# A change to a kernel

A Trainium2 kernel in raw Bass. Each change is traced through the code before it is run; then its result is given, and at the end why.

## The inputs

From the reference program:

~~~python
kernel_name = 'mk_audio_tower_d2_tok_audfeat768_r4_24239d'
~~~

The reference program's inputs, by name, type and shape:

~~~text
x: float32 [4, 64, 750]
L0_tok_w_t3: float32 [1, 4, 3]
L0_tok_b_t3: float32 [1]
L0_tok_w_c3: float32 [1, 4, 3]
L0_tok_b_c3: float32 [1]
L0_tok_w_t5: float32 [1, 4, 5]
L0_tok_b_t5: float32 [1]
L0_tok_w_c5: float32 [1, 4, 5]
L0_tok_b_c5: float32 [1]
L0_tok_w_t7: float32 [1, 4, 7]
L0_tok_b_t7: float32 [1]
L0_tok_w_c7: float32 [1, 4, 7]
L0_tok_b_c7: float32 [1]
L0_attn_Wq: float32 [192, 192]
L0_attn_Wk: float32 [192, 192]
L0_attn_Wv: float32 [192, 192]
L0_attn_Wo: float32 [192, 192]
L0_ffn_norm_w: float32 [192]
L0_ffn_router_w: float32 [8, 192]
L0_ffn_gate_w: float32 [8, 384, 192]
L0_ffn_up_w: float32 [8, 384, 192]
L0_ffn_down_w: float32 [8, 192, 384]
L1_attn_wq: float32 [192, 768]
L1_attn_wk: float32 [192, 768]
L1_attn_wv: float32 [192, 768]
L1_attn_wproj: float32 [768, 192]
L1_attn_bproj: float32 [192]
L1_attn_rk_v: float32 [30, 64]
L1_attn_rk_h: float32 [30, 64]
L1_attn_rv_v: float32 [30, 64]
L1_attn_rv_h: float32 [30, 64]
L1_ffn_Ws: float32 [192, 8]
L1_ffn_bs: float32 [8]
L1_ffn_W1: float32 [8, 192, 768]
L1_ffn_b1: float32 [8, 768]
L1_ffn_W2: float32 [8, 768, 192]
L1_ffn_b2: float32 [8, 192]
~~~

## The kernel

This version passes the check below. Parts that the changes do not touch are left out, as marked.

~~~python
import itertools
import numpy as np
import concourse.bass as bass
from concourse import mybir
from contextlib import ExitStack
F32 = mybir.dt.float32
F32R = mybir.dt.float32r
I32 = mybir.dt.int32
U32 = mybir.dt.uint32
ALU = mybir.AluOpType
ACT = mybir.ActivationFunctionType
AX = mybir.AxisListType
B, D, L = 4, 64, 750
KS = (3, 5, 7)
E = len(KS) * D
CH, P = 6, 125
NT = B * CH
# ... lines 18 to 59 left out
    for k, width in enumerate(KS):
# ... lines 61 to 65 left out
class Chain:
    def __init__(self, eng, sem):
        self.eng, self.sem, self.n = eng, sem, 0
    def __call__(self, ins):
        self.n += 1
        ins.then_inc(self.sem, 1)
        self.eng.wait_ge(self.sem, self.n)
class Stage:
    def __init__(self, nc):
        self.nc, self.stack, self.all = nc, ExitStack(), []
    def enter_context(self, semaphore):
        self.all.append(self.stack.enter_context(semaphore))
        return self.all[-1]
    def close(self):
        with self.nc.Block() as block:
            @block.gpsimd
            def _(pool):
# ... lines 83 to 85 left out
def token_mixer_and_attention(nc, keep, A, h, ident, W4):
    ctx = ExitStack()
    with ctx:
        def sb(name, shape, dt=F32):
            return ctx.enter_context(nc.sbuf_tensor(name, shape, dt))
        def sem(name):
            return keep.enter_context(nc.semaphore(name))
        xd = sb("xd", [D, B, L])
        xT = sb("xT", [P, CH, B, D])
# ... lines 95 to 128 left out
        ones = sb("ones", [128, L])
        S = sb("S", [128, L])
# ... lines 131 to 150 left out
        s_x, s_w, s_cst = sem("s_x"), sem("s_w"), sem("s_cst")
        s_id = sem("s_id")
        s_a, s_v, s_g = sem("s_a"), sem("s_v"), sem("s_g")
        s_xt, s_xtc = sem("s_xt"), sem("s_xtc")
        s_mean, s_var = sem("s_mean"), sem("s_var")
        s_std, s_sd = sem("s_std"), sem("s_sd")
        s_stat, s_statT, s_pool = sem("s_stat"), sem("s_statT"), sem("s_pool")
        s_conv, s_wgt, s_rows, s_rowc = sem("s_conv"), sem("s_wgt"), sem("s_rows"), sem("s_rowc")
        s_bm, s_usq, s_v0, s_phi, s_phiT, s_phic, s_S = (sem(n) for n in (
            "s_bm", "s_usq", "s_v0", "s_phi", "s_phiT", "s_phic", "s_S"))
        s_basis, s_qk, s_Mx, s_xy = (sem(n) for n in ("s_basis", "s_qk", "s_Mx", "s_xy"))
        s_vps, s_T3, s_C, s_Cc = sem("s_vps"), sem("s_T3"), sem("s_C"), sem("s_Cc")
        s_G, s_Gc, s_F = sem("s_G"), sem("s_Gc"), sem("s_F")
        s_u0, s_u0c = sem("s_u0"), sem("s_u0c")
        s_raw, s_w4hi, s_w4lo, s_w4 = sem("s_raw"), sem("s_w4hi"), sem("s_w4lo"), sem("s_w4")
        s_y, s_yn, s_yt, s_ytc, s_o, s_h = (sem(n) for n in ("s_y", "s_yn", "s_yt", "s_ytc", "s_o", "s_h"))
        block = ctx.enter_context(nc.Block())
        @block.sync
        def _(sp):
            for b in range(B):
                sp.dma_start(xd[:, b, :], A["x"][b]).then_inc(s_x, 16)
            sp.dma_start(wt[:], A["wt"]).then_inc(s_w, 16)
            sp.dma_start(wc[:], A["wc"]).then_inc(s_w, 16)
            sp.dma_start(sel[:], A["sel"]).then_inc(s_w, 16)
            sp.dma_start(selxy[:], A["selxy"]).then_inc(s_w, 16)
            sp.dma_start(merge[:], A["merge"]).then_inc(s_w, 16)
            sp.dma_start(one9[:], A["one9"]).then_inc(s_w, 16)
            sp.dma_start(wo[:], A["Wo0T"].rearrange("(k f) e -> f k e", f=96)).then_inc(s_w, 16)
            sp.wait_ge(s_g, 2)
            for to, k in ((wqk[:, 0], "Wq0T"), (wqk[:, 1], "Wk0T"), (wv, "Wv0T")):
                sp.dma_start(to[:, 0, :], A[k][0:128, :]).then_inc(s_w, 16)
                sp.dma_start(to[0:D, 1, :], A[k][128:E, :]).then_inc(s_w, 16)
            for j, k in enumerate("qkv"):
                sp.dma_start(raw[:, j, 0, :], A["a1_w" + k][0:128, :]).then_inc(s_raw, 16)
                for z in range(2):
                    sp.dma_start(raw[64 * z:64 * z + 64, j, 1, :], A["a1_w" + k][128:E, :]).then_inc(s_raw, 16)
            sp.wait_ge(s_x, 64)
            sp.wait_ge(s_w, 208)
# ... lines 189 to 193 left out
        def _(pool):
            pool.memset(ident[:], 0.0).then_inc(s_g, 1)
# ... lines 196 to 214 left out
            pool.memset(basis[:, 2, :, 1:3], -1.0).then_inc(s_cst, 1)
            pool.wait_ge(s_cst, 1)
            pool.memset(w4[64:128, :, 3, :].bitcast(F32), 0.0).then_inc(s_cst, 1)
            pool.wait_ge(s_cst, 2)
# ... lines 219 to 227 left out
        def _(pe):
# ... lines 229 to 241 left out
            nc.tensor.transpose(ps[5][0:17, 0:D], statC[:], ident[0:D, 0:D]).then_inc(s_statT, 1)
            pe.wait_ge(s_w, 208)
# ... lines 244 to 264 left out
            pe.wait_ge(s_cst, 1)
# ... lines 266 to 324 left out
            for t in range(NT + 2):
                if t < NT:
# ... lines 327 to 329 left out
                    nc.tensor.matmul(ps[t % 2][0:P, 0:E + H0], Ft[:, b, c * P:(c + 1) * P], C[:, b, :],
                                     start=True, stop=True).then_inc(s_y, 1)
# ... lines 332 to 350 left out
        def _(act):
            link = Chain(act, s_a)
            for g in range(3):
                act.wait_ge(s_xt, g + 1)
                nc.scalar.activation(xT[:].rearrange("p c b d -> p (c b d)")[:, g * 512:(g + 1) * 512],
                                     ps[g][0:P, :], ACT.Copy).then_inc(s_xtc, 1)
# ... lines 357 to 360 left out
            act.wait_ge(s_cst, 1)
# ... lines 362 to 368 left out
            nc.scalar.activation(poolC[:, 3:3 + D], ps[5][0:17, 0:D], ACT.Copy).then_inc(s_pool, 1)
# ... lines 370 to 373 left out
            for j in range(3):
                nc.scalar.activation(w4[:, j, 0:4:2, :], raw[:, j], ACT.Copy).then_inc(s_w4hi, 1)
# ... lines 376 to 379 left out
            nc.scalar.activation(phiT[:, 4 * P:L], ps[1][:, 0:2 * P], ACT.Copy).then_inc(s_phic, 1)
            act.wait_ge(s_u0, 1)
            nc.scalar.activation(u0row[:, 0:2, :].rearrange("p b e -> p (b e)"), ps[6][0:P, 0:2 * E], ACT.Copy)
            nc.scalar.activation(u0row[:, 2:4, :].rearrange("p b e -> p (b e)"), ps[7][0:P, 0:2 * E],
                                 ACT.Copy).then_inc(s_u0c, 1)
            for b in range(B):
                act.wait_ge(s_C, b + 1)
                nc.scalar.activation(C[:, b, :], ps[7][0:NF, 0:E + H0], ACT.Copy).then_inc(s_Cc, 1)
# ... lines 388 to 394 left out
            for t in range(NT):
# ... lines 396 to 398 left out
                nc.scalar.activation(yT[:, t % 2, :, :].rearrange("f k p -> f (k p)"), ps[6 + t % 2][0:96, 0:2 * P],
                                     ACT.Copy).then_inc(s_ytc, 1)
        @block.vector
        def _(dve):
# ... lines 403 to 405 left out
            dve.wait_ge(s_cst, 1)
# ... lines 407 to 412 left out
            xg = xT[:].rearrange("p c b d -> p (c b) d")
# ... lines 414 to 486 left out
            v.tensor_scalar(S[:], S[:], v0[:, 0:1], None, ALU.add).then_inc(s_S, 1)
# ... lines 488 to 512 left out
            for t in range(NT):
                dve.wait_ge(s_y, t + 1)
# ... lines 515 to 522 left out
            residual(NT - 2)
            residual(NT - 1)
            dve.wait_ge(s_h, NT)
NE, SLOT = 8, 128
# ... lines 527 to 532 stand in the diff
    def __init__(self, name, top, width, gated):
        self.name, self.top, self.width, self.gated = name, top, width, gated
        self.tiles = (NT * P * top - NE) // SLOT + NE
# ... lines 536 to 538 left out
        self.cols = 2 * width if gated else width
        self.kc = width // 128
MOE0 = Moe("m0", 2, 384, True)
MOE1 = Moe("m1", 1, 768, False)
def moe(nc, keep, A, h, ident, cfg, out):
    name, top, S, turns, rest = cfg.name, cfg.top, cfg.tiles, cfg.turns, cfg.rest
    ctx = ExitStack()
    with ctx:
        def sb(n, shape, dt=F32):
# ... lines 548 to 568 stand in the diff
        iotl = sb("iotl", [P, SLOT], BF16)
        padrow = sb("padrow", [128, S])
        who = sb("who", [128, 3, S])
        take = sb("take", [128, RING * (turns + 2)], U32)
        give = sb("give", [128, S], U32)
# ... lines 574 to 585 left out
        pe_ = sb("pe", [P, top, NT])
# ... lines 587 to 589 left out
        iots = sb("iots", [1, S + 2])
        zero = sb("zero", [128, E])
        tri = sb("tri", [P, P])
        ones = sb("ones", [128, NE * NT])
# ... lines 594 to 599 left out
        cum = sb("cum", [128, NE])
        pos = sb("pos", [P, NT, NE])
        posf = sb("posf", [P, top, NT])
# ... lines 603 to 614 stand in the diff
        psG = [ctx.enter_context(nc.psum_tensor(f"{name}_psG{i}", [128, 2, 512], F32)) for i in range(2)]
        nH = cfg.width // 384
        psH = ctx.enter_context(nc.psum_tensor(f"{name}_psH", [128, nH, 512], F32))
        psY = ctx.enter_context(nc.psum_tensor(f"{name}_psY", [128, 512], F32))
        s_w, s_r, s_z, s_X, s_cst = sem("w"), sem("r"), sem("z"), sem("X"), sem("cst")
        s_v, s_ln, s_sd, s_n, s_xn = sem("v"), sem("ln"), sem("sd"), sem("n"), sem("xn")
        s_rt, s_rc, s_lg, s_ls, s_ex, s_m, s_rank, s_pos = (sem(k) for k in (
            "rt", "rc", "lg", "ls", "ex", "m", "rank", "pos"))
        s_eid, s_num, s_b, s_who = sem("eid"), sem("num"), sem("b"), sem("who")
# ... lines 624 to 629 stand in the diff
        block = ctx.enter_context(nc.Block())
        @block.sync
# ... lines 632 to 648 stand in the diff
            for b in range(B):
                for k in range(top):
                    for ps in ROW_PARTS:
                        sp.dma_start(got[k][ps, b * CH:(b + 1) * CH, :],
                                     Y[k * NTOK + b * L:k * NTOK + (b + 1) * L, :].rearrange(
                                         "(c p) e -> p c e", p=P)[ps]).then_inc(s_got[b], 16)
            for b in range(B):
                sp.wait_ge(s_got[b], 16 * len(ROW_PARTS) * top)
            if out is not None:
                for b in range(B):
                    sp.wait_ge(s_res, CH * (b + 1))
                    for ps in ROW_PARTS:
                        sp.dma_start(out[b].rearrange("(c p) e -> p c e", p=P)[ps],
                                     h[ps, b * CH:(b + 1) * CH, :]).then_inc(s_out, 16)
# ... lines 663 to 671 stand in the diff
            pool.memset(tri[:], 1.0)
            pool.iota(iotx[:], pattern=[[0, NT], [1, NE]], base=NE, channel_multiplier=0,
                      allow_small_or_imprecise_dtypes=True)
            pool.iota(iot128[:], pattern=[[SLOT, NT]], base=0, channel_multiplier=0,
                      allow_small_or_imprecise_dtypes=True)
            pool.iota(iott[:], pattern=[[1, S]], base=0, channel_multiplier=0,
                      allow_small_or_imprecise_dtypes=True)
            pool.iota(iotl[:], pattern=[[1, SLOT]], base=0, channel_multiplier=0,
                      allow_small_or_imprecise_dtypes=True)
            pool.iota(num_p[:], pattern=[[0, 1]], base=1, channel_multiplier=1, allow_small_or_imprecise_dtypes=True)
            pool.iota(num_t[:], pattern=[[NT, top], [1, NT]], base=0, channel_multiplier=0,
                      allow_small_or_imprecise_dtypes=True)
            pool.iota(padrow[:], pattern=[[SLOT, S]], base=top * NTOK + 1, channel_multiplier=1,
                      allow_small_or_imprecise_dtypes=True)
            pool.iota(iots[:], pattern=[[1, S + 2]], base=0, channel_multiplier=0,
                      allow_small_or_imprecise_dtypes=True).then_inc(s_z, 1)
# ... lines 688 to 694 stand in the diff
            pool.wait_ge(s_num, 1)
            pool.tensor_tensor(tile1[:, :, :, 1, :].rearrange("p k t s -> p (k t) s"),
                               tile0[:].rearrange("p k t s -> p (k t) s"),
                               num_t[:].rearrange("p k t -> p (k t)").unsqueeze(2).broadcast_to([P, top * NT, S]),
                               ALU.mult).then_inc(s_who, 1)
            def gather(j):
                pool.indirect_dma_start(out=xg[:, j, :], out_offset=None, in_=X,
                                        in_offset=bass.IndirectOffsetOnAxis(ap=rows[:, j, 0:1], axis=0)
                                        ).then_inc(s_in[j], 16)
            def scatter(j):
                pool.indirect_dma_start(
                    out=Y, out_offset=bass.IndirectOffsetOnAxis(ap=rows[:, j, 1:2], axis=0),
                    in_=y[:, j, :], in_offset=None).then_inc(s_st[j], 16)
            pool.wait_ge(s_X, 16 * len(ROW_PARTS) * B)
# ... lines 709 to 713 left out
            with pool.Fori(0, turns) as i:
                for j in range(RING):
                    pool.wait_ge(s_xt, RING * i + (j + 1))
                    pool.wait_ge(s_st[j], 16 * i + 16)
                    pool.tensor_copy(rows[:, j, 0:1], take[:, bass.ds(RING * i + (RING + j), 1)]).then_inc(s_col, 1)
                    pool.tensor_copy(rows[:, j, 1:2], give[:, bass.ds(RING * i + j, 1)]).then_inc(s_col, 1)
# ... lines 720 to 722 left out
                    pool.wait_ge(s_y, RING * i + (j + 2))
# ... lines 724 to 727 left out
            pool.tensor_copy(rows[:, 0:rest, 1], give[:, RING * turns:S]).then_inc(s_col, 1)
            pool.wait_ge(s_col, 2 * RING * turns + 2)
            for j in range(rest):
                pool.wait_ge(s_y, RING * turns + j + 2)
# ... lines 732 to 736 left out
        def _(pe):
            pe.wait_ge(s_r, 32)
            def logits(t):
                pe.wait_ge(s_rc, t + 1)
                for k in range(2):
                    last = nc.tensor.matmul(psX[0:P, 256 + NE * t:256 + NE * t + NE], xnT[:, t % RING, k, :],
                                            wr[:, k, :], start=(k == 0), stop=(k == 1))
                last.then_inc(s_lg, 1)
            for t in range(NT):
                pe.wait_ge(s_xn if cfg.gated else s_n, t + 1)
                if t >= RING:
                    pe.wait_ge(s_rc, t - RING + 1)
                for k in range(2):
                    last = nc.tensor.transpose(psG[t % 2][0:96, t // 2 % 2, k * P:(k + 1) * P],
                                               xn[:, t, 96 * k:96 * k + 96], ident[0:P, 0:P])
                last.then_inc(s_rt, 1)
                if t >= 2:
                    logits(t - 2)
# ... lines 755 to 761 stand in the diff
            pe.wait_ge(s_who, 2)
            for k in range(top):
                pe.wait_ge(s_b, k + 1)
                for t in range(NT):
                    last = nc.tensor.matmul(psY[:, 0:2 * S], lane1[:, k, t, :],
                                            tile1[:, k, t, :, :].rearrange("p n s -> p (n s)"),
# ... lines 768 to 789 stand in the diff
                    pe.wait_ge(s_xc, 1)
                to_columns(j)
            pe.wait_ge(s_xc, 2)
            pe.sem_inc(s_ht, 1)
            pe.sem_inc(s_c, 1)
            owner = [nc.tensor.alloc_register(f"{name}_owner{j}") for j in range(2)]
            nc.tensor.reg_load(owner[0], eid[0:1, 0:1])
            first_products(0, nc.tensor.snap(owner[0], min_val=0, max_val=NE - 1))
            def turn(i, count, ahead):
                for j in range(count):
                    if j < ahead:
                        pe.wait_ge(s_in[(j + 2) % RING], 16 * i + 16 * (1 + (j + 2) // RING))
                        pe.wait_ge(s_xc, RING * i + (j + 2))
# ... lines 803 to 805 left out
                    for k in range(cfg.kc):
                        last = nc.tensor.transpose(psH[:, k // 3, (k % 3) * 128:(k % 3 + 1) * 128],
                                                   hid[:, k * 128:(k + 1) * 128], ident[:])
                    last.then_inc(s_ht, 1)
                    here = nc.tensor.snap(owner[j % 2], min_val=0, max_val=NE - 1)
                    if j < ahead + 1:
                        nc.tensor.reg_load(owner[1 - j % 2], eid[0:1, bass.ds(RING * i + (j + 1), 1)])
                        pe.wait_ge(s_xc, RING * i + (j + 2))
                        first_products(1 - j % 2, nc.tensor.snap(owner[1 - j % 2], min_val=0, max_val=NE - 1))
                    pe.wait_ge(s_hc, RING * i + (j + 2))
                    pe.wait_ge(s_y, RING * i + (j + 1))
# ... lines 817 to 827 stand in the diff
            turn(turns, rest, rest - 2)
        @block.scalar
        def _(act):
            act.wait_ge(s_ln, 1)
            nc.scalar.activation(rstd[:], rstd[:], ACT.Sqrt).then_inc(s_sd, 1)
# ... lines 833 to 861 stand in the diff
                    if j < ahead:
                        act.wait_ge(s_xt, RING * i + (j + 3))
                        columns(j % 2)
# ... lines 865 to 868 left out
        def _(dve):
# ... lines 870 to 882 left out
            if cfg.gated:
# ... lines 884 to 886 left out
            if cfg.gated:
# ... lines 888 to 890 left out
            for t in range(NT + 1):
                if t < NT:
                    v.tensor_scalar(n[:, t, :], h[:, t, :], mv[:, t, 0:1], rstd[:, t:t + 1], ALU.subtract,
                                    ALU.mult).then_inc(s_n, 1)
                if cfg.gated and t:
# ... lines 896 to 901 stand in the diff
            if cfg.gated:
                link(v.tensor_copy(lg[:], lps))
            else:
                link(v.tensor_tensor(lg[:], lps, row[:].unsqueeze(1).broadcast_to([P, NT, NE]), ALU.add))
            link(v.tensor_reduce(lm[:], lg[:], AX.X, ALU.max))
            v.tensor_tensor(lg[:], lg[:], lm[:].unsqueeze(2).broadcast_to([P, NT, NE]), ALU.subtract).then_inc(s_ls, 1)
# ... lines 908 to 911 left out
            dve.wait_ge(s_z, 2)
            for k in range(top):
# ... lines 914 to 921 left out
                if k + 1 < top:
# ... lines 923 to 925 left out
            if top == 2:
# ... lines 927 to 931 left out
            link(v.tensor_copy(tot[:], psG[0][:, 1, 0:NT * NE].rearrange("p (t e) -> p e t", e=NE)))
            link(v.tensor_tensor_scan(inc[:].rearrange(flat), ones[:], tot[:].rearrange(flat), 0.0, ALU.mult, ALU.add))
            link(v.tensor_tensor(exc[:], inc[:], tot[:], ALU.subtract))
            link(v.tensor_tensor(cnt[:], inc[:, :, NT - 1], exc[:, :, 0], ALU.subtract))
# ... lines 936 to 938 left out
            link(v.tensor_tensor_scan(cum[:], ones[:, 0:NE], nt_[:], 0.0, ALU.mult, ALU.add))
            link(v.tensor_tensor(ecmp[:], iots[:].unsqueeze(2).broadcast_to([1, S + 2, NE]),
                                 cum[0:1, :].unsqueeze(1).broadcast_to([1, S + 2, NE]), ALU.is_ge))
            link(v.tensor_reduce(eidf[:], ecmp[:], AX.X, ALU.add))
            link(v.tensor_scalar(eidf[:], eidf[:], float(NE - 1), None, ALU.min))
            v.tensor_copy(eid[:], eidf[:]).then_inc(s_eid, 1)
            link(v.tensor_tensor(cnt[:], cum[:], nt_[:], ALU.subtract))
            link(v.tensor_scalar(cnt[:], cnt[:], float(SLOT), None, ALU.mult))
            link(v.tensor_tensor(cnt[:], cnt[:], exc[:, :, 0], ALU.subtract))
            link(v.tensor_tensor(exc[:], exc[:], cnt[:].unsqueeze(2).broadcast_to([128, NE, NT]), ALU.add))
            link(v.tensor_tensor(pos[:], exc[0:P].rearrange("p e t -> p t e"),
                                 psG[0][0:P, 0, 0:NT * NE].rearrange("p (t e) -> p t e", e=NE), ALU.add))
            for k in range(top):
                link(v.tensor_tensor(tmp[:], pos[:], oh[:, k], ALU.mult))
                link(v.tensor_reduce(posf[:, k, :], tmp[:], AX.X, ALU.add))
            shape = [P, top * NT, S]
            link(v.tensor_copy(posi[:, 0], posf[:]))
            link(v.tensor_scalar(posi[:, 1], posi[:, 0], SLOT_BITS, None, ALU.logical_shift_right))
            link(v.tensor_scalar(posi[:, 0], posi[:, 0], SLOT - 1, None, ALU.bitwise_and))
            link(v.tensor_copy(at[:], posi[:, 1]))
            link(v.tensor_copy(lane[:], posi[:, 0]))
# ... lines 960 to 965 stand in the diff
                                ).then_inc(s_b, 1)
# ... lines 967 to 972 stand in the diff
            link(v.tensor_scalar(who[:, 1, :], who[:, 0, :], 0.0, None, ALU.is_equal))
            link(v.tensor_tensor(who[:, 2, :], who[:, 1, :], padrow[:], ALU.mult))
            link(v.tensor_tensor(who[:, 2, :], who[:, 2, :], who[:, 0, :], ALU.add))
# ... lines 976 to 978 left out
            if top == 2:
                link(v.tensor_scalar(who[:, 1, :], who[:, 0, :], float(NTOK), -float(NTOK), ALU.is_gt, ALU.mult))
                link(v.tensor_tensor(who[:, 0, :], who[:, 0, :], who[:, 1, :], ALU.add))
            link(v.tensor_scalar(who[:, 0, :], who[:, 0, :], -1.0, None, ALU.add))
            v.tensor_copy(take[:, 0:S], who[:, 0, :]).then_inc(s_pos, 1)
# ... lines 984 to 990 stand in the diff
            def hidden_columns(i, j):
                dve.wait_ge(s_ht, RING * i + (j + 2))
                dve.wait_ge(s_c, RING * i + (j + 1))
# ... lines 994 to 1009 stand in the diff
            turn(turns, rest, rest - 1)
            for t in range(NT):
                if t % CH == 0:
                    dve.wait_ge(s_got[t // CH], 16 * len(ROW_PARTS) * top)
                for k in range(top):
                    ins = v.scalar_tensor_tensor(h[:, t, :], got[k][:, t, :], pe_[:, k, t:t + 1], h[:, t, :], ALU.mult,
                                                 ALU.add)
                    if k + 1 < top:
                        link(ins)
                ins.then_inc(s_res, 1)
            dve.wait_ge(s_res, NT)
# ... lines 1021 to 1038 stand in the diff
AHEAD = 10
QLO = 2
LW = 1 + 28 * GRID
HP = 14 * GRID
# ... lines 1043 to 1066 left out
def relative_inputs(f):
    def rows(table, n, g):
        at = np.zeros(n, int) if g is None else np.clip(np.arange(n) - g, -REACH, REACH) + REACH + 1
        return table[at]
    out = {}
    for key, v, hh in (("rq", f["L1_attn_rk_v"], f["L1_attn_rk_h"]), ("rv", f["L1_attn_rv_v"], f["L1_attn_rv_h"])):
        for side, table, n, count in (("v", v, NVG, NVG), ("h", hh, GRID, GRID)):
# ... lines 1074 to 1104 left out
def window_attention(nc, keep, A, h, ident, W4):
    ctx = ExitStack()
    with ctx:
        def sb(n, shape, dt=F32):
            return ctx.enter_context(nc.sbuf_tensor(f"a1_{n}", shape, dt))
        def sem(n):
            return keep.enter_context(nc.semaphore(f"a1_{n}"))
# ... lines 1112 to 1140 left out
        s_bpw = sem("bpw")
        s_bp = sem("bp")
        s_wkv, s_wq, s_wp = sem("wkv"), sem("wq"), sem("wp")
        s_w, s_oh, s_oz, s_og = sem("w"), sem("oh"), sem("oz"), sem("og")
        s_v, s_ln, s_sd = sem("v"), sem("ln"), sem("sd")
# ... lines 1146 to 1184 left out
        sg = {n: sem(n) for n in PER}
        dens = nc.dram_tensor("a1_dens", (HG, L), F32, kind="Internal").ap()
        rdens = nc.dram_tensor("a1_rdens", (HG, L + 1), F32, kind="Internal").ap()
        s_dr, s_dc, s_dw = sem("dr"), sem("dc"), sem("dw")
        s_md, s_db = [sem("md0"), sem("md1")], sem("db")
# ... lines 1190 to 1197 left out
        def _(sp):
# ... lines 1199 to 1206 left out
            sp.dma_start(oh, A["a1_oh"]).then_inc(s_oh, 16)
            sp.dma_start(ohT, A["a1_ohT"]).then_inc(s_oh, 16)
            sp.dma_start(bp[:], A["a1_bp"].partition_broadcast(P)).then_inc(s_bpw, 16)
            load_keys_and_queries(0)
            for t, k in ((rqv, "rqv"), (rqh, "rqh"), (rv, "rv")):
                sp.dma_start(t[:], A["a1_" + k]).then_inc(s_w, 16)
            load_values(0, 0)
            def turn(i, last_batch):
                wait = waiter(sp, i)
                for half in range(2):
# ... lines 1217 to 1221 left out
                    def inverse(pr):
# ... lines 1223 to 1231 left out
                        for par in range(2):
                            sp.dma_start(rdb[64 * par:64 * par + 64, pr, 0:L],
                                         rdens[2 * pr + par, 0:L].partition_broadcast(64)).then_inc(s_db, 16)
# ... lines 1235 to 1240 left out
                    sp.dma_start(wp[:], A["a1_wp"][:, half * NPR:(half + 1) * NPR]).then_inc(s_wp, 16)
# ... lines 1242 to 1261 left out
        def _(pool):
# ... lines 1263 to 1309 left out
        def _(pe):
# ... lines 1311 to 1399 left out
            def query_tables(i, half):
# ... lines 1401 to 1409 left out
                for m, (side, runs) in enumerate(TABLE_SETS):
                    bank_free(m)
                    table = rqv if side == "v" else rqh
# ... lines 1413 to 1592 left out
            pe.wait_ge(s_w, 16 * 3)
# ... lines 1594 to 1601 left out
        def _(act):
# ... lines 1603 to 1647 left out
            def value_tables(i, half):
                wait = waiter(act, i)
                for m, (gs, n) in enumerate(V_SETS):
                    wait("rel_product", half * NSET + m + 2)
                    k = len(gs)
                    nc.scalar.activation(
                        grid_rows(outs, 1, gs, n),
                        r_banks[(1 + m) % 4][:, 0:k * NPR * n].rearrange("p (g h n) -> p h g n", h=NPR, n=n),
                        ACT.Copy).then_inc(sg["rel_v_copied"], 1)
            def boundary(old, new):
# ... lines 1658 to 1663 left out
                relative_rows(act, wait, half, 0, lambda o, x: nc.scalar.activation(o, x, ACT.Copy),
# ... lines 1665 to 1670 left out
                for x in range(HG):
# ... lines 1672 to 1674 left out
                    nc.scalar.activation(vhi[:, x, :, 0:64],
                                         psS[1][0:P, x % 2, 0:HG * HD].rearrange("p (h d) -> p h d", d=HD),
                                         ACT.Copy).then_inc(sg["vhi_ready"], 1)
# ... lines 1678 to 1757 left out
        def _(dve):
# ... lines 1759 to 1778 left out
            def split_tokens(i, g):
# ... lines 1780 to 1786 left out
                v.tensor_tensor(hn[64:128, 2, at], psM[0:64, g % 2, 2 * P:4 * P], hn[0:64, 2, at].bitcast(F32),
                                ALU.subtract).then_inc(sg["columns_ready"], 1)
# ... lines 1789 to 1840 left out
            def boundary(old, new):
                def values_rest(c):
# ... lines 1843 to 1846 left out
                    v.tensor_tensor(vlo[:, c, :, :],
                                    psS[1][0:P, c % 2, 0:HG * HD].rearrange("p (h d) -> p h d", d=HD),
                                    vhi[:, c, :, 0:64].bitcast(F32), ALU.subtract).then_inc(sg["vlo_ready"], 1)
# ... lines 1850 to 1898 left out
            def words(i, half, last_batch):
# ... lines 1900 to 1913 left out
                for x in range(HG * CH):
# ... lines 1915 to 1924 left out
                    v.tensor_tensor(Plo[:, wd % 2, :], PT[:, wd % 2, :], Phi[:, wd % 2, :].bitcast(F32),
                                    ALU.subtract).then_inc(sg["exp_rest"], 1)
# ... lines 1927 to 1985 left out
def build(nc, A, out):
    ctx = ExitStack()
    with ctx:
        h = ctx.enter_context(nc.sbuf_tensor("h", [P, NT, E], F32))
        ident = ctx.enter_context(nc.sbuf_tensor("ident", [128, 128], F32))
# ... lines 1991 to 1998 left out
def kernel(**inputs):
# ... lines 2000 to 2002 left out
    arrays, A = {}, {}
    for name, a in host_inputs(inputs).items():
        a = np.ascontiguousarray(a)
        arrays[f"in_{name}"] = a
        A[name] = nc.dram_tensor(f"in_{name}", a.shape, mybir.dt.from_np(a.dtype), kind="ExternalInput").ap()
# ... lines 2008 to 2011 left out
~~~

## The check

Each version is built for the chip and then run in the instruction-level simulator with its race detector on. The run must end, and the outputs must be finite and agree with the reference within bounds. A version can fail by a data race, a semaphore race, a deadlock, NaN or inf, wrong values, a read of memory that it has not written, or a refusal by the build. The simulator fills memory that was never written with NaN and refuses most reads of bytes that still belong to an earlier tile. The race detector takes semaphore waits and drains, with what follows from them, as order. Queue order serves between TensorE's matmuls and transposes, except in the row-tile case below; on another engine it does not order a compute instruction's write after an earlier compute instruction's read, whatever the distance. It also counts as data races, when nothing orders them, two engines on one PSUM bank and 32-partition quadrant, reads included; two matmuls from different row tiles of one tiling mode into one bank and quadrant; and two Pool instructions in which different Q7 cores both read or both write the same 16 partitions, the cores being counted from each operand's start partition. A wait on an engine's compute instruction covers its earlier compute instructions. Most reads of SBUF or PSUM bytes last written under another tensor's name are refused, padding included.

## Change 1, to the kernel above

~~~diff
--- before.py
+++ after.py
@@ -527,6 +527,8 @@
 SLOT_BITS = SLOT.bit_length() - 1
 BF16 = mybir.dt.bfloat16
 RING = 4
+FIRST = ((0, 0), (0, 1), (1, 0), (2, 2), (2, 3))
+BHI, BLO = 64, 96
 NTOK = NT * P
 ROW_PARTS = (slice(0, 112), slice(112, P))
 class Moe:
@@ -548,21 +550,23 @@
             return ctx.enter_context(nc.sbuf_tensor(f"{name}_{n}", shape, dt))
         def sem(n):
             return keep.enter_context(nc.semaphore(f"{name}_{n}"))
-        kx = 96 if cfg.gated else 97
-        w1 = sb("w1", [kx, NE, 2, cfg.cols])
+        w1 = sb("w1", [128, NE, 4, cfg.cols], F32R)
         w2 = sb("w2", [128, NE, cfg.kc, E])
         wr = sb("wr", [96, 2, NE])
         row = sb("row", [P, E if cfg.gated else NE])
-        b2 = None if cfg.gated else sb("b2", [1, NE, E])
-        n = sb("n", [P, NT, E])
-        xn = sb("xn", [P, NT, E]) if cfg.gated else n
-        got = [xn if cfg.gated else sb("got0", [P, NT, E]), sb("got1", [P, NT, E]) if top == 2 else None]
+        b2 = None if cfg.gated else sb("b2", [128, NE, E])
+        n = sb("n", [P, NT, E]) if cfg.gated else None
+        with ExitStack() as late:
+            lane1 = late.enter_context(nc.sbuf_tensor(f"{name}_lane1", [P, top, NT, SLOT], BF16))
+            xg = late.enter_context(nc.sbuf_tensor(f"{name}_xg", [SLOT, RING, E], F32))
+            y = late.enter_context(nc.sbuf_tensor(f"{name}_y", [SLOT, RING, E], F32))
+        xn = sb("xn", [P, NT, E])
+        if not cfg.gated:
+            n = xn
+        got = [xn, n]
         posi = sb("posi", [P, 2, top, NT], I32)
-        tile0 = sb("tile0", [P, top, NT, S], BF16)
-        tile1 = sb("tile1", [P, top, NT, 2, S], BF16)
         at = sb("at", [P, top, NT], BF16)
         lane = sb("lane", [P, top, NT], BF16)
-        lane1 = sb("lane1", [P, top, NT, SLOT], BF16)
         num_p = sb("num_p", [P, 1])
         num_t = sb("num_t", [P, top, NT], BF16)
         iott = sb("iott", [P, S], BF16)
@@ -603,12 +607,18 @@
         ecmp = sb("ecmp", [1, S + 2, NE])
         eidf = sb("eidf", [1, S + 2])
         eid = sb("eid", [1, S + 2], I32)
-        xg = sb("xg", [SLOT, RING, E])
-        xgT = sb("xgT", [kx, 2, 2, SLOT])
-        act_g = sb("act_g", [SLOT, cfg.width])
+        xB = None if cfg.gated else sb("xB", [128, 2, SLOT], F32R)
+        with ExitStack() as early:
+            def table(n, shape, dt):
+                return early.enter_context(nc.sbuf_tensor(f"{name}_{n}", shape, dt))
+            tile0 = table("tile0", [P, top, NT, S], BF16)
+            tile1 = table("tile1", [P, top, NT, 2, S], BF16)
+            bias_hi = None if cfg.gated else table("bias_hi", [NE, cfg.cols], F32R)
+            bias_lo = None if cfg.gated else table("bias_lo", [NE, cfg.cols], F32R)
+        xT = sb("xT", [128, 2, 3, SLOT], F32R)
+        act_g = sb("act_g", [SLOT, cfg.width]) if cfg.gated else None
         hid = sb("hid", [SLOT, cfg.width])
         hidT = sb("hidT", [128, cfg.width])
-        y = sb("y", [SLOT, RING, E])
         X = nc.dram_tensor(f"{name}_X", (NTOK, E), F32, kind="Internal").ap()
         Y = nc.dram_tensor(f"{name}_Y", (top * NTOK + (S + RING) * SLOT, E), F32, kind="Internal").ap()
         psX = ctx.enter_context(nc.psum_tensor(f"{name}_psX", [128, 512], F32))
@@ -624,6 +634,9 @@
         s_col, s_turn = sem("col"), sem("turn")
         s_in = [sem(f"in{j}") for j in range(RING)]
         s_st = [sem(f"st{j}") for j in range(RING)]
+        s_w1 = [sem(f"w1_{e}") for e in range(NE)]
+        s_wb, s_wh, s_wl = sem("wb"), sem("wh"), sem("wl")
+        s_xh = sem("xh")
         s_xt, s_xc, s_gu, s_sg, s_h, s_ht, s_hc, s_c, s_y = (sem(k) for k in (
             "xt", "xc", "gu", "sg", "h", "ht", "hc", "c", "y"))
         s_got, s_out, s_res = [sem(f"got{b}") for b in range(B)], sem("out"), sem("res")
@@ -632,17 +645,25 @@
         def _(sp):
             sp.dma_start(wr[:], A[f"{name}_wr"]).then_inc(s_r, 16)
             sp.dma_start(row[:], A[f"{name}_row"].partition_broadcast(P)).then_inc(s_r, 16)
+            if not cfg.gated:
+                sp.dma_start(bias_lo[:].bitcast(F32), A[f"{name}_b1"]).then_inc(s_wb, 16)
             for e in range(NE):
-                sp.dma_start(w1[0:96, e], A[f"{name}_w1"][:, e]).then_inc(s_w, 16)
-                sp.dma_start(w2[:, e], A[f"{name}_w2"][:, e]).then_inc(s_w, 16)
-            if not cfg.gated:
-                sp.dma_start(w1[96:97, :, 1, :], A[f"{name}_b1"]).then_inc(s_w, 16)
-                sp.dma_start(b2[:], A[f"{name}_b2"]).then_inc(s_w, 16)
+                sp.dma_start(w1[:, e, 1, :].bitcast(F32), A[f"{name}_w1"][0:128, e]).then_inc(s_w1[e], 16)
+                sp.dma_start(w1[0:64, e, 3, :].bitcast(F32), A[f"{name}_w1"][128:E, e]).then_inc(s_w1[e], 16)
             for b in range(B):
                 sp.wait_ge(s_xn if cfg.gated else s_n, CH * (b + 1))
                 for ps in ROW_PARTS:
                     sp.dma_start(X[b * L:(b + 1) * L, :].rearrange("(c p) e -> p c e", p=P)[ps],
                                  xn[ps, b * CH:(b + 1) * CH, :]).then_inc(s_X, 16)
+            for e in range(NE):
+                sp.dma_start(w2[:, e], A[f"{name}_w2"][:, e]).then_inc(s_w, 16)
+            if not cfg.gated:
+                sp.dma_start(b2[:].rearrange("p x e -> p (x e)"), A[f"{name}_b2"].partition_broadcast(128)
+                             ).then_inc(s_w, 16)
+                sp.wait_ge(s_z, 3)
+                sp.wait_ge(s_wb, 18)
+                for row_, part in ((BHI, bias_hi), (BLO, bias_lo)):
+                    sp.dma_start(w1[row_:row_ + 1, :, 3, :].bitcast(F32), part[:].bitcast(F32)).then_inc(s_w, 16)
             sp.wait_ge(s_X, 16 * len(ROW_PARTS) * B)
             for j in range(RING):
                 sp.wait_ge(s_st[j], 16 * (turns + 1 + (j < rest)))
@@ -663,9 +684,6 @@
                 sp.wait_ge(s_out, 16 * len(ROW_PARTS) * B)
         @block.gpsimd
         def _(pool):
-            if not cfg.gated:
-                pool.memset(xgT[96:97, :, :, :], 1.0).then_inc(s_cst, 1)
-                pool.wait_ge(s_cst, 1)
             pool.memset(zero[:], 0.0).then_inc(s_z, 1)
             pool.memset(ones[:], 1.0)
             pool.memset(take[:, S:], 0)
@@ -688,7 +706,11 @@
             pool.wait_ge(s_z, 2)
             pool.affine_select(out=tri[:], in_=tri[:], compare_op=ALU.is_gt, fill=0.0, base=0,
                                pattern=[[1, P]], channel_multiplier=-1).then_inc(s_cst, 1)
-            pool.wait_ge(s_z, 2)
+            pool.wait_ge(s_cst, 1)
+            if not cfg.gated:
+                pool.memset(xB[64:128].bitcast(F32), 1.0)
+            pool.memset(w1[64:128, :, 3, :].bitcast(F32), 0.0).then_inc(s_z, 1)
+            pool.wait_ge(s_z, 3)
             for j in range(RING):
                 row0 = top * NTOK + (S + j) * SLOT
                 pool.dma_start(Y[row0:row0 + SLOT, :], zero[:]).then_inc(s_st[j], 16)
@@ -755,7 +777,7 @@
             logits(NT - 2)
             logits(NT - 1)
             pe.wait_ge(s_m, 1)
-            pe.wait_ge(s_cst, 1 if cfg.gated else 2)
+            pe.wait_ge(s_cst, 1)
             mm = msk[:].rearrange("p t e -> p (t e)")
             nc.tensor.matmul(psG[0][0:P, 0, 0:NT * NE], tri[:], mm, start=True, stop=True)
             nc.tensor.matmul(psG[0][:, 1, 0:NT * NE], ones[0:P, 0:128], mm, start=True, stop=True).then_inc(s_rank, 1)
@@ -768,22 +790,25 @@
                                             start=(k == 0 and t == 0), stop=(k == top - 1 and t == NT - 1))
             last.then_inc(s_rank, 1)
             def to_columns(buf):
-                for k in range(2):
-                    last = nc.tensor.transpose(psX[0:96, k * SLOT:(k + 1) * SLOT], xg[:, buf, 96 * k:96 * k + 96],
-                                               ident[:])
+                nc.tensor.transpose(psX[:, 0:SLOT], xg[:, buf, 0:128], ident[:])
+                last = nc.tensor.transpose(psX[0:64, SLOT:2 * SLOT], xg[:, buf, 128:E], ident[:])
                 last.then_inc(s_xt, 1)
             def first_products(buf, e):
                 half = cfg.cols // 2
                 for g in range(2):
-                    for k in range(2):
-                        kr = 96 if k == 0 else kx
-                        last = nc.tensor.matmul(psG[buf][:, g, 0:half], xgT[0:kr, buf, k, :],
-                                                w1[0:kr, bass.ds(e, 1), k, g * half:(g + 1) * half].rearrange(
+                    for x, (m, k) in enumerate(FIRST):
+                        tokens, rows_ = xT[:, buf, m, :], 128
+                        if k == 3 and not cfg.gated:
+                            tokens, rows_ = xB[0:BLO + 1, buf, :], BLO + 1
+                        last = nc.tensor.matmul(psG[buf][:, g, 0:half], tokens,
+                                                w1[0:rows_, bass.ds(e, 1), k, g * half:(g + 1) * half].rearrange(
                                                     "d o f -> d (o f)"),
-                                                start=(k == 0), stop=(k == 1))
-                last.then_inc(s_gu, 1)
+                                                start=(x == 0), stop=(x == len(FIRST) - 1))
+                    last.then_inc(s_gu, 1)
             pe.wait_ge(s_eid, 1)
-            pe.wait_ge(s_w, 16 * (2 * NE + (0 if cfg.gated else 2)))
+            pe.wait_ge(s_w, 16 * (NE + (0 if cfg.gated else 3)))
+            pe.wait_ge(s_wl, NE)
+            pe.wait_ge(s_z, 3)
             for j in range(2):
                 pe.wait_ge(s_in[j], 16)
                 if j:
@@ -817,11 +842,7 @@
                     for k in range(cfg.kc):
                         last = nc.tensor.matmul(psY[:, 0:E], hidT[:, k * 128:(k + 1) * 128],
                                                 w2[:, bass.ds(here, 1), k, :].rearrange("f o e -> f (o e)"),
-                                                start=(k == 0), stop=(cfg.gated and k == cfg.kc - 1))
-                    if not cfg.gated:
-                        last = nc.tensor.matmul(psY[:, 0:E], ones[0:1, 0:128],
-                                                b2[:, bass.ds(here, 1), :].rearrange("f o e -> f (o e)"),
-                                                start=False, stop=True)
+                                                start=(k == 0), stop=(k == cfg.kc - 1))
                     last.then_inc(s_c, 1)
             with pe.Fori(0, turns) as i:
                 turn(i, RING, RING)
@@ -833,29 +854,40 @@
             if cfg.gated:
                 act.wait_ge(s_ln, 2)
                 nc.scalar.activation(msq[:], msq[:], ACT.Sqrt).then_inc(s_sd, 1)
+            def round_weights(e):
+                act.wait_ge(s_w1[e], 32)
+                nc.scalar.activation(w1[:, e, 0, :], w1[:, e, 1, :].bitcast(F32), ACT.Copy)
+                nc.scalar.activation(w1[64:128, e, 2, :], w1[0:64, e, 3, :].bitcast(F32), ACT.Copy)
+                nc.scalar.activation(w1[0:64, e, 2, :], w1[0:64, e, 3, :].bitcast(F32), ACT.Copy).then_inc(s_wh, 1)
+            if not cfg.gated:
+                act.wait_ge(s_wb, 16)
+                nc.scalar.activation(bias_hi[:], bias_lo[:].bitcast(F32), ACT.Copy).then_inc(s_wb, 1)
             for t in range(NT):
                 act.wait_ge(s_rt, t + 1)
                 if t >= RING:
                     act.wait_ge(s_lg, t - RING + 1)
                 nc.scalar.activation(xnT[:, t % RING, :, :].rearrange("d k p -> d (k p)"),
                                      psG[t % 2][0:96, t // 2 % 2, 0:2 * P], ACT.Copy).then_inc(s_rc, 1)
+                if t % 3 == 2:
+                    round_weights(t // 3)
             act.wait_ge(s_ls, 1)
             nc.scalar.activation(lg[:], lg[:], ACT.Exp).then_inc(s_ex, 1)
             def columns(buf):
-                nc.scalar.activation(xgT[0:96, buf, :, :].rearrange("d k p -> d (k p)"), psX[0:96, 0:2 * SLOT],
-                                     ACT.Copy).then_inc(s_xc, 1)
-            if not cfg.gated:
-                act.wait_ge(s_z, 2)
+                nc.scalar.activation(xT[:, buf, 0, :], psX[:, 0:SLOT], ACT.Copy)
+                if not cfg.gated:
+                    nc.scalar.activation(xB[0:64, buf, :], psX[0:64, SLOT:2 * SLOT], ACT.Copy)
+                nc.scalar.activation(xT[0:64, buf, 2, :], psX[0:64, SLOT:2 * SLOT], ACT.Copy).then_inc(s_xh, 1)
             for j in range(2):
                 act.wait_ge(s_xt, j + 1)
                 columns(j)
             def turn(i, count, ahead):
                 for j in range(count):
-                    act.wait_ge(s_gu, RING * i + (j + 1))
                     if cfg.gated:
+                        act.wait_ge(s_gu, 2 * RING * i + (2 * j + 1))
                         act.wait_ge(s_h, RING * i + (j + 1))
                         nc.scalar.activation(act_g[:], psG[j % 2][:, 0, 0:384], ACT.Silu).then_inc(s_sg, 1)
                     else:
+                        act.wait_ge(s_gu, 2 * RING * i + (2 * j + 2))
                         act.wait_ge(s_ht, RING * i + (j + 1))
                         nc.scalar.activation(hid[:].rearrange("p (a f) -> p a f", a=2), psG[j % 2][:, :, 0:384],
                                              ACT.Gelu).then_inc(s_h, 1)
@@ -896,6 +928,19 @@
                     dve.wait_ge(s_n, t)
                     v.scalar_tensor_tensor(xn[:, t - 1, :], n[:, t - 1, :], msq[:, t - 1:t], row[:], ALU.mult,
                                            ALU.mult).then_inc(s_xn, 1)
+            def rest_of_weights(e):
+                dve.wait_ge(s_wh, e + 1)
+                v.tensor_tensor(w1[:, e, 1, :], w1[:, e, 1, :].bitcast(F32), w1[:, e, 0, :].bitcast(F32), ALU.subtract)
+                v.tensor_tensor(w1[0:64, e, 3, :], w1[0:64, e, 3, :].bitcast(F32), w1[0:64, e, 2, :].bitcast(F32),
+                                ALU.subtract).then_inc(s_wl, 1)
+            soon = 5 if cfg.gated else NE
+            for e in range(soon):
+                rest_of_weights(e)
+            if cfg.gated:
+                link(v.tensor_tensor(h[:], h[:], n[:], ALU.add))
+            else:
+                dve.wait_ge(s_wb, 17)
+                v.tensor_tensor(bias_lo[:], bias_lo[:].bitcast(F32), bias_hi[:].bitcast(F32), ALU.subtract).then_inc(s_wb, 1)
             dve.wait_ge(s_lg, NT)
             dve.wait_ge(s_r, 32)
             lps = psX[0:P, 256:256 + NT * NE].rearrange("p (t e) -> p t e", e=NE)
@@ -960,6 +1005,7 @@
             v.tensor_tensor(tile0[:].rearrange("p k t s -> p (k t) s"),
                             at[:].rearrange("p k t -> p (k t)").unsqueeze(2).broadcast_to(shape),
                             iott[:].unsqueeze(1).broadcast_to(shape), ALU.is_equal).then_inc(s_num, 1)
+            dve.wait_ge(s_X, 16 * len(ROW_PARTS) * B)
             for k in range(top):
                 v.tensor_tensor(lane1[:, k], iotl[:].unsqueeze(1).broadcast_to([P, NT, SLOT]),
                                 lane[:, k, :].unsqueeze(2).broadcast_to([P, NT, SLOT]), ALU.is_equal
@@ -967,6 +1013,8 @@
             dve.wait_ge(s_num, 1)
             v.tensor_scalar(tile1[:, :, :, 0, :].rearrange("p k t s -> p (k t) s"),
                             tile0[:].rearrange("p k t s -> p (k t) s"), num_p[:], None, ALU.mult).then_inc(s_who, 1)
+            for e in range(soon, NE):
+                rest_of_weights(e)
             dve.wait_ge(s_rank, 2)
             link(v.tensor_copy(who[:, 2, :], psY[:, 0:S]))
             link(v.scalar_tensor_tensor(who[:, 0, :], psY[:, S:2 * S], float(P), who[:, 2, :], ALU.mult, ALU.add))
@@ -984,7 +1032,13 @@
             v.sem_inc(s_h, 1)
             v.sem_inc(s_hc, 1)
             v.sem_inc(s_y, 1)
+            def rest_of_tokens(i, j):
+                dve.wait_ge(s_xh, RING * i + (j + 1))
+                v.tensor_tensor(xT[:, j % 2, 1, :], psX[:, 0:SLOT], xT[:, j % 2, 0, :].bitcast(F32), ALU.subtract)
+                v.tensor_tensor(xT[64:128, j % 2, 2, :], psX[0:64, SLOT:2 * SLOT],
+                                xT[0:64, j % 2, 2, :].bitcast(F32), ALU.subtract).then_inc(s_xc, 1)
             def gated_hidden(i, j):
+                dve.wait_ge(s_gu, 2 * RING * i + (2 * j + 2))
                 dve.wait_ge(s_sg, RING * i + (j + 1))
                 dve.wait_ge(s_ht, RING * i + (j + 1))
                 v.tensor_tensor(hid[:], act_g[:], psG[j % 2][:, 1, 0:384], ALU.mult).then_inc(s_h, 1)
@@ -994,16 +1048,29 @@
                 v.tensor_copy(hidT[:].rearrange("p (a f) -> p a f", a=nH), psH[:, :, 0:384]).then_inc(s_hc, 1)
             def turn(i, count, ahead):
                 for j in range(count):
+                    if j < ahead - (count < RING):
+                        rest_of_tokens(i, j + 2)
                     if cfg.gated and j < ahead:
                         gated_hidden(i, j + 1)
                     dve.wait_ge(s_c, RING * i + (j + 2))
                     dve.wait_ge(s_st[j], 16 * i + 16)
-                    v.tensor_copy(y[:, j, :], psY[:, 0:E]).then_inc(s_y, 1)
+                    if cfg.gated:
+                        v.tensor_copy(y[:, j, :], psY[:, 0:E]).then_inc(s_y, 1)
+                    else:
+                        nc.vector.reg_load(owner, eid[0:1, bass.ds(RING * i + j, 1)])
+                        here = nc.vector.snap(owner, min_val=0, max_val=NE - 1)
+                        v.tensor_tensor(y[:, j, :], psY[:, 0:E], b2[:, bass.ds(here, 1), :].rearrange(
+                            "p o e -> p (o e)"), ALU.add).then_inc(s_y, 1)
                     if j < ahead:
                         hidden_columns(i, j + 1)
+            rest_of_tokens(0, 0)
+            rest_of_tokens(0, 1)
+            owner = None if cfg.gated else nc.vector.alloc_register(f"{name}_expert")
             if cfg.gated:
-                link(v.tensor_tensor(h[:], h[:], n[:], ALU.add))
                 gated_hidden(0, 0)
+            else:
+                dve.wait_ge(s_eid, 1)
+                dve.wait_ge(s_w, 16 * (NE + 3))
             hidden_columns(0, 0)
             with dve.Fori(0, turns) as i:
                 turn(i, RING, RING)
@@ -1021,18 +1088,17 @@
 def moe_inputs(f):
     t = np.ascontiguousarray
     gu = np.concatenate([f["L0_ffn_gate_w"], f["L0_ffn_up_w"]], axis=1)
-    w1 = f["L1_ffn_W1"].reshape(NE, 2, 96, 768).transpose(2, 0, 1, 3)
     return {
         "m0_wr": t(f["L0_ffn_router_w"].T.reshape(2, 96, NE).transpose(1, 0, 2)),
         "m0_row": f["L0_ffn_norm_w"],
-        "m0_w1": t(gu.transpose(2, 0, 1).reshape(2, 96, NE, 768).transpose(1, 2, 0, 3)),
+        "m0_w1": t(gu.transpose(2, 0, 1)),
         "m0_w2": t(f["L0_ffn_down_w"].transpose(2, 0, 1).reshape(3, 128, NE, E).transpose(1, 2, 0, 3)),
         "m1_wr": t(f["L1_ffn_Ws"].reshape(2, 96, NE).transpose(1, 0, 2)),
         "m1_row": f["L1_ffn_bs"],
-        "m1_w1": t(w1),
-        "m1_b1": t(f["L1_ffn_b1"].reshape(1, NE, 768)),
+        "m1_w1": t(f["L1_ffn_W1"].transpose(1, 0, 2)),
+        "m1_b1": f["L1_ffn_b1"],
         "m1_w2": t(f["L1_ffn_W2"].reshape(NE, 6, 128, E).transpose(2, 0, 1, 3)),
-        "m1_b2": t(f["L1_ffn_b2"].reshape(1, NE, E)),
+        "m1_b2": t(f["L1_ffn_b2"].reshape(NE * E)),
     }
 NH, HD, GRID, REACH = 12, 64, 27, 14
 HG = 6
~~~

### Trace

1. Hunks in order.
 - `FIRST`, `BHI=64`, `BLO=96` are added.
 - `w1` becomes `[128,NE,4,cols]` F32R. `b2` spans 128 partitions. `lane1`, `xg`, `y` go into a closed `late` stack, and `xn` follows; `got=[xn,n]`.
 - `xB` is new. `tile0`, `tile1`, `bias_hi`, `bias_lo` go into a closed `early` stack, with `xT`, `act_g`, `hid`, `hidT` after it.
 - New semaphores: `s_w1[8]`, `s_wb`, `s_wh`, `s_wl`, `s_xh`.
 - SP: w1 halves load first; `w2`, `b2` and bias rows load after the X stores.
 - Pool: `xB` and `w1[64:128,:,3]` memsets, with `s_z` reaching 3.
 - PE: 128+64 transposes, five products per half, two `s_gu` increments per tile, no bias matmul for `b2`.
 - ACT: `round_weights`, `bias_hi`, `columns` into `xT`/`xB`.
 - DVE: `rest_of_weights`, `rest_of_tokens`, a wait on `s_X`, `b2` added through a register.
 - Host layouts follow.

2. Overlay of `xn`. `xn` takes 24·192·4 = 18432 bytes. `late` takes 12288+3072+3072 = 18432 for m0 and 12288 for m1. Can `lane1` overwrite an `xn` still being read? Its readers are the PE transposes and the X stores. DVE passed `dve.wait_ge(s_lg, NT)`, which covers the transposes, and the added `dve.wait_ge(s_X, 16 * len(ROW_PARTS) * B)` covers all eight stores. The gather into `xg` also follows `s_X`, and its indices come from `who`, after `s_lg`. The final loads into `got[0]=xn` follow the scatter counts on `s_st`, hence the last `y` and `xg` reads. Each later read is of bytes rewritten under the reading name.

3. Does m0 still need `n` when `got[1]=n` is loaded? `h += n` moved up, behind the last `dve.wait_ge(s_n, t)` with t=24, so n is complete and earlier h reads are ordered. Its `link` waits before DVE continues. The load comes after all scatters. Closed.

4. Overlay of `early`. m0: 5184+10368 = 15552 against 3072+1536·3 = 7680. m1: 1488+2976+6144 = 10608 against 9216. The first overwriter is ACT `columns(0)` into `xT`, after `s_xt`. PE raised that after `s_rank` work reading `tile1`, after `s_in[0]`, and after `pe.wait_ge(s_w, 16 * (NE + 3))`, which includes both bias-row DMAs that read `bias_hi`/`bias_lo`. `hid` and `hidT` come later still. The new names are wholly written before use: `xT` slot 2 gets 0:64 from ACT and 64:128 from DVE.

5. Space. For m1 the printed large items are h+ident 18944, w1 98304, w2 36864, b2 6144, xn 18432, xB 1024, early 10608: 190320 bytes. For m0: 18944+98304+18432+18432+18432+15552 = 168096, plus row 768. The Trainium skill puts usable space near 208 KiB, 212992 bytes. Small tables add an estimated 17 to 25 KB, and some declarations are left out (574–585, 594–599), so the exact total cannot be formed. It looks tight, and the overlays appear sized for it. Some risk remains.

6. Pool cores. Do the memsets at partition 64 meet earlier ones at 0 on other cores? `affine_select(...).then_inc(s_cst, 1)` then `pool.wait_ge(s_cst, 1)` stands before them. Both new memsets start at 64, so their cores agree, and `pool.wait_ge(s_z, 3)` follows. PE waits `s_z` 3, covering `xB` too. PE's `s_cst` target of 1 matches the one remaining printed increment. Closed.

7. Weights. DMA writes slots 1 and 3 (0:64); `s_w1[e]` reaches 32. ACT writes slots 0 and 2 and raises `s_wh`. DVE waits e+1 and subtracts in place, raising `s_wl`. Experts are rounded at t=2,5,…,23, all eight. m0 does five subtractions early and three after `tile1`; PE waits `s_wl` 8. Can DVE block ACT here? ACT's loop needs only `s_rt`, `s_lg` and loads; `s_xn` was already complete. No cycle.

8. Bias. `s_wb`: DMA 16, ACT to 17, DVE to 18, SP waits 18; each step waits for its predecessor, so no other increment can meet a wait. SP reaches that wait after issuing the X stores that DVE needs later. Rows 64 and 96 are written after `s_z` 3, so the memset cannot erase them. `s_w` totals 8+1+2 = 11 DMAs, as waited on PE and DVE.

9. Is the bias DMA legal? Destination `w1[row_:row_+1, :, 3, :]` is [1,8,768] and source `part[:]` is [8,768]: 6144 elements on both sides, with differing dims. Each side takes its partitions from dim 0, as the Trainium skill's DMA page has it: one partition against eight. The Trainium skill does not say that the shapes must match, and a builder refusal cannot be established. The order (expert, column) agrees.

10. Arithmetic. `FIRST` gives hi·hi, hi·lo, lo·hi on 128 features; slot 2 gives [hi;lo]·[hi;hi]; slot 3 gives hi·lo with zeros below for m0. For m1 `xB[0:97]` holds hi and ones, against low weights, bias high at row 64, zeros at 65–95 and bias low at 96. Every read row is written. Host transposes give (192,8,768), matching the slices.

11. Token pipeline. psX is one bank with PE, ACT and DVE. Prologue: `s_xt`=1, ACT copies, `s_xh`=1, DVE subtracts, `s_xc`=1, and only then PE's second transposes. ACT and DVE never read together, because ACT's next read needs `s_xt` from after `s_xc`. Middle trip i=3, j=1: PE waits `s_xc` 15, transposes tile 15, `s_xt` 16; ACT waits 12+4=16; DVE `rest_of_tokens(3,3)` waits `s_xh` 16. The `xT` buffer was last read by tile 13's products, issued before those transposes, so the `s_xt` wait covers them.

12. Tail. Tile counts are 54 and 31; rest of 2 and 3 fits the tile prefetch (13 and 7 turns). The lines setting them are left out. DVE's `ahead - (count < RING)` is then rest-2, the same as PE's. ACT's tail call is left out.

13. `s_gu`. Tile x finishes at 2x+1 and 2x+2. m0 ACT reads bank 0 after 2x+1 while PE may write bank 1: different banks. DVE waits 2x+2 before bank 1; m1 ACT waits 2x+2 for both. Does DVE's early `rest_of_tokens(0,2)` deadlock? PE posts tile 2 before needing tile 0's hidden; ACT does Silu(0), needing `s_gu` 1, then `columns`; DVE has already done `gated_hidden(0)` and `hidden_columns(0)`. It advances.

14. `b2`: DVE waits `s_eid` and `s_w`, then `reg_load` and `snap` per tile. `psY` is the only PSUM input. `rest_of_tokens` also has one PSUM and one SBUF input, and the SBUF pairs in `rest_of_weights` both start at partition 0, so the quadrant hang cannot arise.

15. Weighing. No fault follows from the printed lines. Residual doubts are the space total and the differing dims of the bias DMA, both refusals by the build. The riskiest new access is `lane1` over `xn`, closed by DVE's new wait on `s_X`. The forecast is a pass.

Verdict before the run: it passes the check (chance of passing: 72 in 100).

### Result

The version passed the check. It also gave the right result on a Trainium2 chip.

## Why change 1 passed

A near version deadlocked:

~~~text
DeadlockException: Deadlock detected!
simulate(): machine quiescent with 32 timeline(s) still parked — deadlock:
  core 0 I-11360: parked on SemWait { wait: SyncWait { sync_type: semaphore, id: 113, ant_name: Some("m1_st0"), wait_mode: sem_ge_imm, wait_value: Some(144), wait_reg: None }, receive_overhead_ns: 0 }
  core 0 I-11412: parked on SemWait { wait: SyncWait { sync_type: semaphore, id: 122, ant_name: Some("m1_num"), wait_mode: sem_ge_imm, wait_value: Some(1), wait_reg: None }, receive_overhead_ns: 35 }
[cut]
~~~

From that version to this one:

~~~diff
--- before.py
+++ after.py
@@ -778,5 +778,5 @@
             logits(NT - 1)
             pe.wait_ge(s_m, 1)
-            pe.wait_ge(s_cst, 1 if cfg.gated else 2)
+            pe.wait_ge(s_cst, 1)
             mm = msk[:].rearrange("p t e -> p (t e)")
             nc.tensor.matmul(psG[0][0:P, 0, 0:NT * NE], tri[:], mm, start=True, stop=True)
~~~

The change deletes Pool's `pool.memset(xgT[96:97, :, :, :], 1.0).then_inc(s_cst, 1)`, which for m1 supplied one of two `s_cst` increments. What is printed leaves one, on `affine_select`, whose output `tri` PE needs. Pool's own new `pool.wait_ge(s_cst, 1)` and PE's target must therefore both be 1. The line that keeps this right is PE's `pe.wait_ge(s_cst, 1)`.

The near version kept `pe.wait_ge(s_cst, 1 if cfg.gated else 2)`. For m0, which is gated, the target is 1 either way; for m1 it is 2, which no printed increment reaches. PE then never issues the `tri` and `ones` matmuls that raise `s_rank`. DVE reads their `psG[0]` results for `tot`, so it likely stalls before `tile0`, whose instruction raises `s_num`; the DVE wait itself is left out.

The message fits. `m1_num` is parked at 1, likely Pool's `pool.wait_ge(s_num, 1)`. `m1_st0` is parked at 144, which is 16·9 = 16·(7+1+1): SP waiting for scatters that never start. Only m1 semaphores appear in the uncut part. The PE wait itself is not in it, so naming it rests on the diff, whose only change is that line. The rule, that a wait must be reachable by its increments, comes from the code. The near version on a chip: not run.

The trace in hindsight. Step 6 decided it: "PE's `s_cst` target of 1 matches the one remaining printed increment". That is exactly the line separating the two versions.

Step 5 is false in one number. It says "18944+98304+18432+18432+18432+15552 = 168096"; the sum is 188096. With `row` it is 188864, still below m1's 190320.

The 17 to 25 KB for small tables in step 5 was an estimate over partly left-out declarations. Step 12 guessed the turns; the message's 144 supports 7 turns with a non-zero rest for m1. Steps 11 and 13 relied on where PE's `to_columns` call inside `turn` sits, which is left out; only the prologue call is printed.

The pass settles both open doubts, space and the [1,8,768] against [8,768] bias DMA: the build accepted them, and the chip run gave right values.

To carry over. When a change removes an instruction that increments a semaphore, recount every wait on that semaphore for each configuration, since a target that is conditional on the configuration can become unreachable in only one of them.
